# A change to a kernel

A Trainium2 kernel in raw Bass for eight cores. Each change is traced through the code before it is run; then its result is given, and at the end why.

## The inputs

From the reference program:

~~~python
kernel_name = 'mk_early_fusion_d1_tok_img2048_r4_c209aa'
~~~

The reference program's inputs, by name, type and shape, before any split over the cores:

~~~text
x: float32 [8, 192, 64, 2]
txt: float32 [8, 128, 512]
L0_tok_log_dt: float32 [192]
L0_tok_B_ri: float32 [192, 64, 2]
L0_tok_inv_A_real: float32 [192, 64]
L0_tok_A_imag: float32 [192, 64]
L0_attn_Wq: float32 [512, 512]
L0_attn_Wk: float32 [512, 128]
L0_attn_Wv: float32 [512, 128]
L0_attn_Wo: float32 [512, 512]
L0_ffn_w1: float32 [2048, 512]
L0_ffn_b1: float32 [2048]
L0_ffn_w2: float32 [512, 2048]
L0_ffn_b2: float32 [512]
~~~

## The kernel

This version passes the check below. Parts that the changes do not touch are left out, as marked.

~~~python
from contextlib import ExitStack
import numpy as np
import concourse.bass as bass
from concourse import mybir
from concourse.alu_op_type import AluOpType as ALU
ACT = mybir.ActivationFunctionType
AX = mybir.AxisListType
F32 = mybir.dt.float32
BF16 = mybir.dt.bfloat16
I32 = mybir.dt.int32
CORES = 8
P = 128
TOK, TXT, D = 192, 128, 512
SEQ = TOK + TXT
TILES = ((0, P), (P, P), (2 * P, SEQ - 2 * P))
NT = len(TILES)
NS = 64
HEADS, KV, DK = 32, 8, 16
GQ = HEADS // KV
PAIRS = DK // 2
INNER = 2048
KC = D // P
IC = INNER // P
STEP = 32
BLOCKS = D // STEP
# ... lines 26 to 38 left out
NEG = -1.0e30
TINY = 1.0e-37
def spread(ap, axis, n):
    ap = ap.unsqueeze(axis)
    shape = list(ap.shape)
    shape[axis] = n
    return ap.to_broadcast(shape)
class Chain:
    def __init__(self, engine, sem):
        self.engine, self.sem, self.k = engine, sem, 0
    def link(self, ins):
        self.k += 1
        ins.then_inc(self.sem, 1)
    def wait(self, step=None):
        self.engine.wait_ge(self.sem, self.k if step is None else step)
def make_consts():
    pair = np.arange(PAIRS, dtype=np.float32)
    theta = np.float32(1.0) / np.power(np.float32(10000.0), np.float32(2.0) * pair / np.float32(DK)).astype(np.float32)
    ang = (np.arange(SEQ, dtype=np.float32)[:, None] * theta[None, :]).astype(np.float32)
    cos, sin = (np.tile(f(ang).astype(np.float32).T, (P // PAIRS, 1)) for f in (np.cos, np.sin))
    rope = np.stack([cos, sin, sin, cos], axis=1)
    ident = np.eye(P, dtype=np.float32)
    i = np.arange(P)
    hidden = lambda row, col: np.where(col > row, np.float32(NEG), np.float32(0))
    above = hidden(i[:, None], i[None, :])
    above64 = hidden(i[:, None] % 64, i[None, :64])
    below = above.T
    below64 = hidden(i[None, :64], i[:, None] % 64)
    order = np.zeros((P, P), np.float32)
    order[i, i - i % STEP + np.where(i % STEP < HALF, HALF + i % STEP, STEP - 1 - i % STEP)] = 1.0
    lower = (i % (2 * DK) < DK)
    halves = np.stack([lower, ~lower], axis=1).astype(np.float32)
# ... lines 71 to 76 stand in the diff
def lay_out(x, txt, L0_tok_log_dt, L0_tok_B_ri, L0_tok_inv_A_real, L0_tok_A_imag, L0_attn_Wq, L0_attn_Wk, L0_attn_Wv, L0_attn_Wo,
            L0_ffn_w1, L0_ffn_b1, L0_ffn_w2, L0_ffn_b2):
    arr = lambda a: np.asarray(a, dtype=np.float32)
    by_parts = lambda a: arr(a).reshape(GROUPS, 2, STEP, -1).transpose(1, 0, 2, 3).reshape(arr(a).shape)
    modes = lambda a: by_parts(a).reshape(2, TAB, NS).transpose(0, 2, 1).reshape(P, TAB)
    log_dt = np.repeat(by_parts(L0_tok_log_dt).reshape(2, 1, TAB), NS, axis=1).reshape(P, TAB)
    parts = lambda a: [modes(a[..., 0]), modes(a[..., 1])]
    shared = [log_dt, modes(L0_tok_inv_A_real), modes(L0_tok_A_imag)] + parts(arr(L0_tok_B_ri))
    split = lambda w: np.ascontiguousarray(arr(w).reshape(KC, P, -1, PAIRS, 2).transpose(1, 0, 4, 2, 3).reshape(P, KC, 2, -1))
    blocks = lambda w, n: np.ascontiguousarray(arr(w).reshape(n, P, -1).transpose(1, 0, 2))
    by_groups = lambda w: arr(w).reshape(KC, 2, GQ, DK, D).transpose(0, 2, 1, 3, 4).reshape(D, D)
    rope, consts = make_consts()
    padding = np.zeros((2, HEADS * SEQ // 2), np.float32)
    padding[1] = np.full(HEADS * SEQ // 2, 0x3F803F80, np.uint32).view(np.float32)
    same = {
        "rope": rope, "consts": consts, "padding": padding, "wq": split(L0_attn_Wq), "wk": split(L0_attn_Wk),
        "wv": blocks(L0_attn_Wv, KC), "wo": blocks(by_groups(L0_attn_Wo), KC),
        "w1": blocks(arr(L0_ffn_w1).T, KC), "w2": blocks(arr(L0_ffn_w2).T, IC),
        "b1": np.ascontiguousarray(arr(L0_ffn_b1)), "b2": np.ascontiguousarray(arr(L0_ffn_b2)),
    }
    maps = []
    for core in range(CORES):
        own = {"ssm": np.ascontiguousarray(np.stack(shared + parts(arr(x)[core]), axis=1)), "txt": np.ascontiguousarray(arr(txt)[core])}
        maps.append({**same, **own})
    return maps
MAGNITUDE = 0x7FFFFFFF
def state_space(nc, env, ssm_in, X, heads):
    with ExitStack() as ctx:
        sb = lambda n, s, d=F32: ctx.enter_context(nc.sbuf_tensor(n, s, d))
        sem = lambda n: ctx.enter_context(nc.semaphore(n))
        consts = env["consts"]
# ... lines 108 to 113 left out
        S = {n: small[:, j, :] for j, n in enumerate(single)} | {n: wide[:, j] for j, n in enumerate(pairs)}
# ... lines 115 to 124 left out
        V, W = sb("ssm_v", [P, 2, GROUPS, STEP, STEP]), sb("ssm_w", [P, 2, BLOCKS, TAB])
        A, B = sb("ssm_a", [P, 2, NW, TAB]), sb("ssm_b", [P, 2, NW, TAB])
        IDX = 64
        KT = sb("ssm_kt", [GROUPS * STEP, IDX, GROUPS, BLOCKS])
# ... lines 129 to 146 left out
        def tokens_out(half, tile):
            rows = P if tile == 0 else IDX
            cols = slice(half * D // 2, (half + 1) * D // 2)
            return X[0:rows, tile, cols].rearrange("p (c a) -> p c a", a=STEP), psX[half][tile][0:rows]
# ... lines 151 to 164 left out
        def _(act):
# ... lines 166 to 170 left out
            def magnitudes_v(steps):
                for e in steps:
                    a = HALF + e if e < HALF else STEP - 1 - e
                    go(magv[:, e, :], S["ARA"], ACT.Exp, scale=float(a)).then_inc(s_magv, 1)
# ... lines 175 to 177 left out
            go(S["TH"], S["AR"], ACT.Tanh, scale=0.5).then_inc(s_exp, 1)
# ... lines 179 to 181 left out
            for j, c in enumerate(CHV):
                for k in range(c.start, c.stop):
                    go(fv[:, 1, k, :], turns[:, :], ACT.Copy, scale=float(k)).then_inc(s_xv, 1)
# ... lines 185 to 187 left out
            for k in range(NW):
                go(fw[:, 1, k, :], blocks[:, :], ACT.Copy, scale=float(k)).then_inc(s_xw, 1)
# ... lines 190 to 192 left out
            go(S["SH"], turns[:, :], ACT.Sin, scale=TWO_PI / 2).then_inc(s_coefsin, 1)
            go(turned[:, 1, :], S["FF"][:, 0, :], ACT.Sin, scale=TWO_PI).then_inc(s_coefsin, 1)
            go(turned[:, 2, :], S["FF"][:, 1, :], ACT.Sin, scale=-TWO_PI).then_inc(s_coefsin, 1)
            go(turned[:, 0::3, :], S["AA"], ACT.Sin, scale=-TWO_PI, bias=plus).then_inc(s_coefsin, 1)
            act.wait_ge(s_av, 2)
            go(fv[:, 0], fv[:, 0], ACT.Sin, scale=-TWO_PI, bias=plus).then_inc(s_sv, 1)
            go(fv[:, 1], fv[:, 1], ACT.Sin, scale=-TWO_PI).then_inc(s_sv, 1)
            act.wait_ge(s_aw, 1)
            go(fw[:, 2], fw[:, 0], ACT.Sin, scale=TWO_PI, bias=minus).then_inc(s_sw, 1)
            go(fw[:, 1], fw[:, 1], ACT.Sin, scale=-TWO_PI).then_inc(s_sw, 1)
            act.wait_ge(s_sw, 1)
            go(fw[:, 0], fw[:, 0], ACT.Sin, scale=-TWO_PI, bias=plus).then_inc(s_sw, 1)
            magnitudes_v(range(EARLY, STEP))
            for e in range(BLOCKS):
                c = BLOCKS // 2 + e if e < BLOCKS // 2 else BLOCKS - 1 - e
                go(magw[:, e, :], S["ARA"], ACT.Exp, scale=float(STEP * c)).then_inc(s_magw, 1)
            for t, b in BY_ACT:
                act.wait_ge(s_kmm, 2 * b + t + 1)
                to, of = rows_in(t, b)
                nc.scalar.copy(to, of).then_inc(s_kact, 1)
            for half in range(2):
                act.wait_ge(s_kturn, half + 1)
                nc.scalar.copy(*tokens_out(half, 0)).then_inc(s_kx, 1)
        @block.vector
        def _(dve):
# ... lines 218 to 228 left out
            two = lambda x: spread(g(x), 1, 2)
            stats, mv = env["ln_stats"], env["ln_mv"]
            def statistics(t):
                ch.link(nc.vector.bn_stats(stats[:, t, :], X[:, t, :]))
# ... lines 233 to 314 left out
            def wrap(f, r, done):
                nc.vector.scalar_tensor_tensor(out=f, in0=r, scalar=ROUND, in1=f, op0=ALU.subtract, op1=ALU.subtract).then_inc(done, 1)
            def size(to, f, done):
                nc.vector.tensor_scalar(to.bitcast(I32), f.bitcast(I32), MAGNITUDE, None, ALU.bitwise_and).then_inc(done, 1)
# ... lines 319 to 329 left out
            for j, c in enumerate(CHV):
# ... lines 331 to 361 left out
            by = lambda j: spread(S["Q"][:, j], 1, 2 * NW)
# ... lines 363 to 385 left out
            for t, b in BY_DVE:
                dve.wait_ge(s_kmm, 2 * b + t + 1)
                to, of = rows_in(t, b)
                nc.vector.tensor_copy(to, of).then_inc(s_kdve, 1)
# ... lines 390 to 395 left out
        def _(pe):
            pe.wait_ge(s_v, 3 + GROUPS)
            for b, (r0, r1) in enumerate(UNITS):
                pe.wait_ge(s_w, 3 * (b + 1))
                for r in range(r0, r1):
                    for part in range(2):
                        for t in range(2):
                            rows = slice(t * NS, (t + 1) * NS)
                            mm = nc.tensor.matmul(products(t, b)[:, r - r0], V[rows, part, :, :, r].rearrange("p j e -> p (j e)"),
                                                  W[rows, part, :, r::STEP].rearrange("p c j -> p j c"), start=(part == 0), stop=(part == 1))
                            if r == r1 - 1 and part == 1:
                                mm.then_inc(s_kmm, 1)
# ... lines 408 to 410 left out
            for half in range(2):
                for c in range(half * BLOCKS // 2, (half + 1) * BLOCKS // 2):
                    e = c - BLOCKS // 2 if c >= BLOCKS // 2 else BLOCKS - 1 - c
                    for j in range(GROUPS):
                        rows, (tile, p0) = slice(j * STEP, (j + 1) * STEP), divmod(j * IDX, P)
                        mm = nc.tensor.matmul(psX[half][tile][p0:p0 + IDX, c % (BLOCKS // 2), :], KT[rows, :, j, e],
                                              consts[rows, ORDER + j * STEP:ORDER + (j + 1) * STEP], start=True, stop=True)
                mm.then_inc(s_kturn, 1)
            for _ in range(CLOCK):
                nc.tensor.matmul(psK[0][3][:, 0:256], consts[:, 0:P], consts[:, 0:256], start=True, stop=True)
class Heads:
    ROWS = 3 * DK
    def __init__(self, nc, sb, sem, k_rows, q_rows, padding):
        self.nc, self.padding = nc, padding
        self.q = sb("heads_q", [P, HEADS, SEQ], BF16)
        self.k = sb("heads_k", [P, KV, SEQ], BF16)
# ... lines 427 to 431 left out
    def fill(self, engine):
        zeros, ones = self.padding[0:1, :], self.padding[1:2, 0:KV * SEQ // 2]
        fills = ((self.k[32:64, :, :], ones), (self.k[64:P, :, :], zeros[:, 0:KV * SEQ // 2]), (self.q[32:P, :, :], zeros))
        for rows, of in fills:
            flat = rows.rearrange("p h t -> p (h t)").bitcast(F32)
            engine.dma_start(flat, of[0, :].partition_broadcast(flat.shape[0])).then_inc(self.s_fill, 16)
    def more(self, sb):
# ... lines 439 to 441 left out
        self.parts = sb("rope_parts", [P, 3, 2, 2, SEQ], BF16)
    def store_part(self, engine, u, part):
        rows = self.scratch[u][:, part * DK:(part + 1) * DK, :].rearrange("h (c e) t -> h c (e t)", e=2)
        engine.dma_start(rows, self.parts[0:self.rows[u], u, part].rearrange("p e t -> p (e t)")).then_inc(self.s_stored[u], 16)
# ... lines 446 to 452 left out
def project(nc, env, heads, X, signs):
    with ExitStack() as ctx:
        sb = lambda n, s, d=F32: ctx.enter_context(nc.sbuf_tensor(n, s, d))
        sem = lambda n: ctx.enter_context(nc.semaphore(n))
        consts, rope = env["consts"], env["rope"]
        ident = consts[:, 0:P]
        Z, zT = sb("ln1_z", [P, NT, D]), sb("ln1_zt", [P, KC, SEQ])
# ... lines 460 to 462 left out
        products, rot = sb("rope_products", [P, 4, SEQ]), sb("rope_sums", [P, 2, 2, SEQ])
        parts = heads.parts
        psE = [ctx.enter_context(nc.psum_tensor(f"psE{i}", [P, 2, 512], F32)) for i in range(2)]
        psV = ctx.enter_context(nc.psum_tensor("psV", [P, NT, KV, DK], F32))
# ... lines 467 to 470 left out
        psT = [psE[k // 2][:, k % 2, 0:SEQ] for k in range(KC)]
# ... lines 472 to 488 left out
        def _(dve):
            ch = Chain(dve, s_ln)
            ch.link(nc.vector.bn_stats(stats[:, 1, :], X[:, 1, :]))
            ch.wait()
            nc.vector.bn_aggr(mv[:, 1, :], stats[:, 1, :]).then_inc(s_var, 1)
            dve.wait_ge(s_rstd, 1)
            for t in range(NT):
                r = TILES[t][1]
                nc.vector.tensor_scalar(Z[0:r, t, :], X[0:r, t, :], mv[0:r, t, 0:1], rstd[0:r, t:t + 1], ALU.subtract, ALU.mult).then_inc(s_z, 1)
            for k in (1, 3):
                dve.wait_ge(s_zt, k + 1)
                nc.vector.tensor_copy(zT[:, k, :], psT[k]).then_inc(s_zout, 1)
            for u, (rows, _, _) in enumerate(UNITS):
                dve.wait_ge(s_qk, u + 1)
                dve.wait_ge(env["s_rope"], 16)
                if u == 0:
                    for j in range(4):
                        half = slice((j % 2) * rows, (j % 2 + 1) * rows)
                        nc.vector.tensor_tensor(products[0:rows, j, :], psE[0][half, 0, 0:SEQ], rope[half, j, :], ALU.mult).then_inc(s_prod, 1)
                else:
                    for j in range(2):
                        nc.vector.tensor_tensor(products[:, 2 * j:2 * j + 2, :], psE[u % 2][:, :, 0:SEQ], rope[:, 2 * j:2 * j + 2, :],
                                                ALU.mult).then_inc(s_prod, 1)
                dve.wait_ge(s_prod, 2 * u + 4)
                nc.vector.tensor_tensor(rot[0:rows, u % 2, 0, :], products[0:rows, 0, :], products[0:rows, 1, :], ALU.subtract).then_inc(s_rot, 1)
                nc.vector.tensor_tensor(rot[0:rows, u % 2, 1, :], products[0:rows, 2, :], products[0:rows, 3, :], ALU.add).then_inc(s_rot, 1)
                for eo in range(2):
                    dve.wait_ge(s_rot, 2 * u + eo + 1)
                    dve.wait_ge(s_hi, 2 * u + eo + 1)
# ... lines 518 to 523 stand in the diff
            pool.wait_ge(s_var, 1)
            nc.gpsimd.tensor_tensor(var[:, :], mv[:, :, 1], power[:, 1, :], ALU.add).then_inc(s_var, 1)
            pool.wait_ge(s_var, 2)
            nc.gpsimd.tensor_tensor(rstd[:, :], var[:, :], power[:, 0, :], ALU.pow).then_inc(s_rstd, 1)
            halves = lambda a: a.rearrange("p (j h d) -> p j h d", h=2, d=DK)
            for odd in range(2):
                ones = slice(DK * (1 - odd), DK * (1 - odd) + DK)
                nc.gpsimd.memset(heads.v[:, :, odd::2, ones], 1.0)
                nc.gpsimd.memset(heads.v_last[:, odd::2, ones], 1.0)
                nc.gpsimd.tensor_copy(halves(heads.swap[:, :])[:, :, odd, :], halves(ident)[:, :, 1 - odd, :])
        @block.scalar
        def _(act):
# ... lines 536 to 541 stand in the diff
            for u, (rows, _, _) in enumerate(UNITS):
                for i in range(signs.DURING_PROJECTION[u]):
                    chunk = sum(signs.DURING_PROJECTION[:u]) + i
                    signs.sign(act, chunk)
                    signs.size(act, chunk)
                for eo in range(2):
                    act.wait_ge(s_rot, 2 * u + eo + 1)
                    nc.scalar.copy(parts[0:rows, u, 0, eo], rot[0:rows, u % 2, eo]).then_inc(s_hi, 1)
            nc.scalar.activation(warm[:, :], ident[:, 0:1], ACT.Exp)
            act.wait_ge(s_v, 1)
            for odd in range(2):
                values = slice(DK * odd, DK * odd + DK)
                nc.scalar.copy(heads.v[:, :, odd::2, values], psV[:, 0:2, odd::2])
                nc.scalar.copy(heads.v_last[:, odd::2, values], psV[:, 2, odd::2])
        @block.tensor
        def _(pe):
            pe.wait_ge(env["s_attn_w"], 64)
            for _ in range(CLOCK):
                nc.tensor.matmul(psV[:, 0].rearrange("p g d -> p (g d)"), ident, consts[:, 0:KV * DK], start=True, stop=True)
            for t, (t0, r) in enumerate(TILES):
                pe.wait_ge(s_z, t + 1)
                for k in range(KC):
                    mm = nc.tensor.transpose(psT[k][:, t0:t0 + r], Z[0:r, t, k * P:(k + 1) * P], ident[0:r, 0:r])
                    if t == NT - 1:
                        mm.then_inc(s_zt, 1)
            pe.wait_ge(s_zout, KC)
            for u, (rows, name, c0) in enumerate(UNITS):
                if u == 2:
                    pe.wait_ge(s_prod, 4)
                if u == 0:
                    for k in range(KC):
                        for eo in range(2):
                            mm = nc.tensor.matmul(psE[0][eo * rows:(eo + 1) * rows, 0, 0:SEQ], env[name][:, k, eo, :], zT[:, k, :],
                                                  start=(k == 0), stop=(k == KC - 1))
                else:
                    for eo in range(2):
                        for k in range(KC):
                            mm = nc.tensor.matmul(psE[u % 2][:, eo, 0:SEQ], env[name][:, k, eo, c0:c0 + P], zT[:, k, :],
                                                  start=(k == 0), stop=(k == KC - 1))
                mm.then_inc(s_qk, 1)
            for t, (t0, r, p0) in enumerate(((0, P, 0), (P, P, 0), (2 * P, 64, 0), (2 * P, 64, 64))):
                for k in range(KC):
                    mm = nc.tensor.matmul(psV[p0:p0 + r, min(t, 2)].rearrange("p g d -> p (g d)"), zT[:, k, t0:t0 + r], env["wv"][:, k, :],
                                          start=(k == 0), stop=(k == KC - 1))
            mm.then_inc(s_v, 1)
def project_heads(nc, env, k, done=None, tiles=range(NT)):
    for t in tiles:
        t0, r = TILES[t]
        for p0 in range(0, P, r):
            mm = nc.tensor.matmul(env["banks"][t][p0:p0 + r, :], env["att"][:, k, t0:t0 + r], env["wo"][:, k, :], start=(k == 0), stop=(k == KC - 1))
        if done is not None:
            mm.then_inc(done, 1)
def attention(nc, env, heads, X, signs):
    with ExitStack() as ctx:
# ... lines 596 to 602 stand in the diff
        mx, mx2 = sb("mx", [P, 2, HEADS]), sb("mx2", [P, HEADS // 2])
        mh, mh2 = sb("mh", [P, KV, 2, 2, GQ], BF16), sb("mh2", [P, KV, 2, 2], BF16)
        mT, mT2 = sb("mT", [2 * GQ, KV, 2 * P], BF16), sb("mT2", [GQ, KV, P], BF16)
        prob = sb("prob", [P, 2, 2 * GQ, 512])
        warm = sb("gelu_table", [P, 1])
        prob2 = sb("prob2", [P, KC, 4, 64])
        num, den, rden = sb("num", [P, SEQ]), sb("den", [P, SEQ]), sb("rden", [P, SEQ])
        odd_num, odd_den = sb("odd_num", [P, SEQ]), sb("odd_den", [P, SEQ])
        att = env["att"]
        RING, psM = NT, env["banks"]
        psS = [ctx.enter_context(nc.psum_tensor(f"psS{i}", [P, 512], F32)) for i in range(RING)]
        psW = [ctx.enter_context(nc.psum_tensor(f"psW{i}", [P, 512], F32)) for i in range(2)]
        s_use, s_free, s_split, s_mh = sem("s_small_bank_full"), sem("s_small_bank_free"), sem("s_split"), sem("s_max_parts")
        s_mrow, s_kk, s_exp, s_part = [sem(f"s_max_rows{i}") for i in range(KV)], sem("s_scores"), sem("s_exp"), sem("s_max_high")
        s_keep = sem("s_causal")
        s_nd, s_odd, s_den, s_num, s_swap, s_rden, s_att = (
            sem(n) for n in ("s_weighted", "s_odd_part", "s_den", "s_num", "s_den_in_place", "s_rden", "s_att"))
        block = ctx.enter_context(nc.Block())
        UNITS, LATER = 5, SEQ - P
        uses, tiles, AHEAD = [], [], 3
        for g in range(-AHEAD, KV):
            m = g + AHEAD
            for unit in range(UNITS):
                if m < KV:
                    uses.append(("max", m, unit))
                if unit == 1 and 0 <= m - 1 < KV:
                    uses.append(("turn", m - 1))
            if g >= 0:
                tiles += [("head", GQ * g + h) for h in range(GQ)]
                if g % 2:
                    tiles.append(("last", g // 2))
        EVEN_WEIGHTED, ODD_WEIGHTED, ODD_PART, JOIN, IN_PLACE, INVERT, NORMALISE, PROJECT = 4, 0, 1, (1, 0), (1, 1), ((1, 2), (1, 3)), (1, 4), (0, 1, 2)
        TAIL = ["weighted", (1, 0), "in place", (1, 1), (2, 0), (3, 0)]
        SPANS = (slice(0, P), slice(P, SEQ))
        number = {what: n for n, what in enumerate(uses)}
        place = {what: n for n, what in enumerate(tiles)}
        @block.sync
        def _(sp):
            heads.load(sp, 2)
            for g in range(KV):
                sp.wait_ge(s_free, number[("turn", g)] + 1)
                rows = q[R:RM, GQ * g:GQ * g + GQ]
                sp.dma_start(rows[:, :, 0:2 * P], mT[:, g, :]).then_inc(s_mrow[g], 16)
                sp.dma_start(rows[:, :, 2 * P:SEQ].rearrange("r (u e) t -> r u e t", e=2), mT2[:, g, :].rearrange("p (e t) -> p e t", e=2)).then_inc(s_mrow[g], 16)
            b1_in, b2_in = env["bias_in"]
            sp.dma_start(env["b1"][:, :], b1_in.partition_broadcast(P)).then_inc(env["s_bias"], 16)
            sp.dma_start(env["b2"][:, :], b2_in.partition_broadcast(P)).then_inc(env["s_bias"], 16)
            for half in range(2):
                rows, c = slice(half * P // 2, (half + 1) * P // 2), half * INNER // 2
                sp.dma_start(env["b1_halves"][rows, :], b1_in[c:c + INNER // 2].partition_broadcast(P // 2)).then_inc(env["s_bias"], 16)
            for g in range(KV):
                sp.wait_ge(s_mrow[g], 32)
        @block.tensor
        def _(pe):
            def bank(*what):
                n = number[what]
                if n >= RING:
                    pe.wait_ge(s_free, n - RING + 1)
                return psM[n % RING]
            def score_bank(*what):
                n = place[what]
                if n >= RING:
                    pe.wait_ge(s_exp, n - RING + 1)
                return psS[n % RING]
            def maxima(g, unit):
                o = bank("max", g, unit)
                qr, k = q, kk
# ... lines 670 to 685 stand in the diff
                o = bank("turn", g)[:, :].bitcast(BF16)
                nc.tensor.transpose(o[0:GQ, 2 * P:3 * P], mh2[:, g].rearrange("p r u -> p (r u)"), identb[:, :])
                for t in range(2):
                    mm = nc.tensor.transpose(o[0:2 * GQ, t * P:(t + 1) * P], mh[:, g, t].rearrange("p r h -> p (r h)"), identb[:, :])
                mm.then_inc(s_use, 1)
            def scores(head):
                g = head // GQ
                if head % GQ == 0:
                    pe.wait_ge(s_mrow[g], 32)
                o = score_bank("head", head)
                nc.tensor.matmul(o[:, 0:LATER], kk[:, g, P:2 * P], q[:, head, P:SEQ], start=True, stop=False, skip_group_check=True)
                nc.tensor.matmul(o[:, LATER:512], kk[:, g, 0:P], q[:, head, :], start=False, stop=True, skip_group_check=True).then_inc(s_kk, 1)
            def last_scores(m):
                o = score_bank("last", m)[:, 0:256].rearrange("p (j t) -> p j t", j=4)
                nc.tensor.matmul(o, identb[:, :], spread(hideT2, 1, 4), start=True, stop=False, skip_group_check=True)
                for j in range(4):
                    for h in range(2):
                        head = 2 * GQ * m + 2 * j + h
                        mm = nc.tensor.matmul(o[64 * h:64 * h + 64, j, :], kk[:, head // GQ, 2 * P:SEQ], q[:, head, 2 * P:SEQ],
                                              start=False, stop=(j == 3), skip_group_check=True)
                mm.then_inc(s_kk, 1)
            def weighted(g):
                m, odd = g // 2, g % 2
                pe.wait_ge(s_keep, GQ * g + GQ)
                if m:
                    pe.wait_ge(s_rden, 2 * m) if odd else pe.wait_ge(s_num, m)
                o = psW[odd]
                for part in range(2):
                    c, cols = (slice(0, SEQ), slice(LATER, 512)) if part == 0 else (slice(P, SEQ), slice(0, LATER))
                    for h in range(GQ):
                        nc.tensor.matmul(o[32 * h:32 * h + 32, c], heads.v[:, part, g, :], prob[:, m % 2, GQ * odd + h, cols],
                                         start=(part == 0), stop=False, skip_group_check=True)
            def weighted_last(g):
# ... lines 719 to 721 left out
                for h in range(GQ):
                    half = slice(64 * (h % 2), 64 * (h % 2) + 64)
                    mm = nc.tensor.matmul(o[32 * h:32 * h + 32, 2 * P:SEQ], heads.v_last[half, g, :], prob2[half, m, 2 * odd + h // 2, :],
                                          start=False, stop=True, skip_group_check=True)
                mm.then_inc(s_nd, 1)
            def sums_in_place(m):
                pe.wait_ge(s_den, m + 1)
                pe.wait_ge(s_odd, 2 * m + 2)
                nc.tensor.matmul(psW[1][:, 0:SEQ], heads.swap[:, :], den[:, :], start=True, stop=True).then_inc(s_swap, 1)
            for g in range(-AHEAD, KV):
# ... lines 732 to 734 left out
                for unit in range(UNITS):
                    if m < KV:
                        maxima(m, unit)
                    if g >= 0 and unit < GQ:
                        scores(GQ * g + unit)
# ... lines 740 to 767 left out
        def _(act):
# ... lines 769 to 776 left out
            def odd_part(m):
                act.wait_ge(s_nd, 2 * m + 2)
                for n, (to, mask, read) in enumerate(((odd_den, lower, s_den), (odd_num, upper, s_num))):
                    if m:
                        act.wait_ge(read, m)
                    nc.scalar.activation(to[:, :], psW[1][:, 0:SEQ], ACT.Copy, scale=mask).then_inc(s_odd, 1)
            for n, (what, i) in enumerate(tiles):
                act.wait_ge(s_kk, n + 1)
                o = psS[n % RING]
                if what == "head":
                    g = i // GQ
                    if g >= 4 and i % (2 * GQ) == 0:
                        act.wait_ge(s_nd, g - 2)
                    nc.scalar.activation(prob[:, (g // 2) % 2, i % (2 * GQ), :], o[:, :], ACT.Exp, scale=DK ** -0.5).then_inc(s_exp, 1)
                else:
                    nc.scalar.activation(prob2[:, i].rearrange("p j t -> p (j t)"), o[:, 0:256], ACT.Exp, scale=DK ** -0.5).then_inc(s_exp, 1)
                if what == "head" and i // GQ >= 2 and i % (2 * GQ) == ODD_PART:
                    odd_part(i // (2 * GQ) - 1)
                chunk = first + EARLY + n // LOAD_EVERY
                if n % LOAD_EVERY == 0 and chunk < signs.CHUNKS:
                    signs.load(act, chunk)
                for j, after in enumerate(MADE_AFTER):
                    if after == n:
                        made = first + EARLY + j // 2
                        signs.size(act, made) if j % 2 else signs.sign(act, made)
            odd_part(KC - 1)
            act.wait_ge(s_exp, len(tiles))
            nc.scalar.activation(warm[:, :], consts[:, 0:1], ACT.Gelu)
        @block.vector
        def _(dve):
            ch = Chain(dve, s_split)
            def maxima(g, unit):
                n = number[("max", g, unit)]
# ... lines 810 to 821 stand in the diff
                n = number[("turn", g)]
                dve.wait_ge(s_use, n + 1)
                o = psM[n % RING][:, :].bitcast(BF16)
                ch.link(nc.vector.tensor_copy(mT2[:, g, :], o[0:GQ, 2 * P:3 * P]))
                ch.wait()
                nc.vector.tensor_copy(mT[:, g, :], o[0:2 * GQ, 0:2 * P]).then_inc(s_free, 1)
            def join(m):
                stt = nc.vector.scalar_tensor_tensor
                even = psW[0][:, 0:SEQ]
                dve.wait_ge(s_nd, 2 * m + 1)
                dve.wait_ge(s_odd, 2 * m + 1)
                if m:
                    dve.wait_ge(s_swap, m)
                stt(out=den[:, :], in0=even, scalar=upper, in1=odd_den[:, :], op0=ALU.mult, op1=ALU.add).then_inc(s_den, 1)
                dve.wait_ge(s_odd, 2 * m + 2)
                if m:
                    dve.wait_ge(s_att, 2 * m)
                stt(out=num[:, :], in0=even, scalar=lower, in1=odd_num[:, :], op0=ALU.mult, op1=ALU.add).then_inc(s_num, 1)
            def invert(m, span):
                dve.wait_ge(s_swap, m + 1)
                c = SPANS[span]
                nc.vector.reciprocal(rden[:, c], psW[1][:, c]).then_inc(s_rden, 1)
            def normalise(m, span):
                dve.wait_ge(s_rden, 2 * m + span + 1)
                dve.wait_ge(s_num, m + 1)
                c = SPANS[span]
                nc.vector.tensor_tensor(att[:, m, c], num[:, c], rden[:, c], ALU.mult).then_inc(s_att, 1)
            for g in range(-AHEAD, KV):
# ... lines 850 to 869 left out
        def _(pool):
            select = nc.gpsimd.affine_select
            def max_parts(g):
                h, u = slice(GQ * g, GQ * g + GQ), slice(2 * g, 2 * g + 2)
                pool.wait_ge(s_free, number[("max", g, UNITS - 1)] + 1)
                nc.gpsimd.tensor_copy(mh[:, g, :, 0, :], mx[:, :, h]).then_inc(s_part, 1)
                nc.gpsimd.tensor_copy(mh2[:, g, 0, :], mx2[:, u]).then_inc(s_part, 1)
                pool.wait_ge(s_part, 2 * g + 2)
                nc.gpsimd.tensor_tensor(mh[:, g, :, 1, :], mx[:, :, h], mh[:, g, :, 0, :], ALU.subtract).then_inc(s_mh, 1)
                nc.gpsimd.tensor_tensor(mh2[:, g, 1, :], mx2[:, u], mh2[:, g, 0, :], ALU.subtract).then_inc(s_mh, 1)
            def causal(head):
                pool.wait_ge(s_exp, place[("head", head)] + 1)
                own = prob[:, (head // (2 * GQ)) % 2, head % (2 * GQ), 0:2 * LATER].rearrange("p (t c) -> p t c", t=2)[:, :, 0:P]
                select(own, own, [[0, 2], [1, P]], ALU.is_ge, 0.0, base=0, channel_multiplier=-1).then_inc(s_keep, 1)
            for g in range(-AHEAD, KV):
                if g >= 0:
                    for h in range(GQ - 1):
                        causal(GQ * g + h)
                if g + AHEAD < KV:
                    max_parts(g + AHEAD)
                if g >= 0:
                    causal(GQ * g + GQ - 1)
class Signs:
# ... lines 893 to 914 left out
    def size(self, act, i):
        act.wait_ge(self.s_sign, i + 1)
        w, half = self.stage[:, i % self.RING, :], self.CHUNKS // 2
        self.nc.scalar.activation(w, w, ACT.Abs, accum_out=self.sizes[:, i // half, i % half:i % half + 1]).then_inc(self.s_size, 1)
# ... lines 919 to 927 left out
def feed_forward(nc, env, signs, X, out):
    QUARTERS = (4, 4, 2)
# ... lines 930 to 940 left out
    HALF_ROWS = P // 2
    OUT_COLUMNS = [slice(0, D)] * (NT - 1) + [slice(0, D // 2)]
    with ExitStack() as ctx:
        sb = lambda n, s, d=F32: ctx.enter_context(nc.sbuf_tensor(n, s, d))
        sem = lambda n: ctx.enter_context(nc.semaphore(n))
        ident, b1, b2, mv, numbers = env["consts"][:, 0:P], env["b1"], env["b2"], env["ln_mv"], env["numbers"]
# ... lines 947 to 959 left out
        psY = [ctx.enter_context(nc.psum_tensor("psY", [P, 512], F32)), psH[2], psH[3]]
# ... lines 961 to 969 left out
        number = {what: u for u, what in enumerate(turns)}
        by_vector = [("inner", 0, q) for parts in BY_VECTOR.values() for q in parts]
# ... lines 972 to 980 left out
        def _(sp):
            for n, (t0, r) in enumerate(TILES):
# ... lines 983 to 988 left out
        def _(dve):
            stats = env["ln_stats"]
            def residual(n):
                dve.wait_ge(s_wo, n + 1)
                nc.vector.tensor_tensor(X[:, n, :], psP[n][:, :], X[:, n, :], ALU.add).then_inc(s_res, 1)
            def statistics(n):
                dve.wait_ge(s_res, n + 1)
                nc.vector.bn_stats(stats[:, n, :], X[:, n, :]).then_inc(s_stat, 1)
# ... lines 997 to 999 left out
            def center(n):
                dve.wait_ge(s_mv, n + 1)
                nc.vector.tensor_scalar(z[:, n, :], X[:, n, :], mv[:, n, 0:1], None, ALU.subtract).then_inc(s_center, 1)
            def largest_input(n):
                dve.wait_ge(s_minus, n) if n else dve.wait_ge(s_center, 1)
                nc.vector.tensor_reduce(az[:, n:n + 1], z[:, n, :], AX.X, ALU.max, apply_absolute_value=True).then_inc(s_az, 1)
# ... lines 1006 to 1019 left out
            def largest(n, q):
                dve.wait_ge(s_gelu, FIRST[n] + q + 1)
                nc.vector.tensor_reduce(ag4[:, n, q:q + 1], g[:, n, columns(n, q)], AX.X, ALU.max, apply_absolute_value=True).then_inc(s_agp, 1)
            def of_row(n):
                parts = QUARTERS[n]
                whole = n < NT - 1
                peak, squares = (ag[:, n:n + 1], ss[:, n:n + 1]) if whole else (own[:, 0:1], own[:, 1:2])
                done = s_ag if whole else s_half
                dve.wait_ge(s_agp, FIRST[n + 1])
                nc.vector.tensor_reduce(peak, ag4[:, n, 0:parts], AX.X, ALU.max).then_inc(done, 1)
                dve.wait_ge(s_sq, FIRST[n + 1])
                nc.vector.tensor_reduce(squares, ss4[:, n, 0:parts], AX.X, ALU.add).then_inc(done, 1)
# ... lines 1032 to 1051 left out
            def weights_total(layer):
                dve.wait_ge(signs.s_size, (layer + 1) * signs.CHUNKS // 2)
                nc.vector.tensor_reduce(total[:, layer:layer + 1], signs.sizes[:, layer, :], AX.X, ALU.add).then_inc(s_total, 1)
# ... lines 1055 to 1077 left out
            for u, (n, q) in enumerate(INNER_PARTS):
# ... lines 1079 to 1099 left out
        def _(pool):
            tt = nc.gpsimd.tensor_tensor
            ch = Chain(pool, s_p)
            def link(ins):
                ch.link(ins)
                ch.wait()
            ts = nc.gpsimd.tensor_scalar
            def limit(n, sc, size):
                of = lambda j: sc[:, j, n:n + 1]
                link(ts(of(PEAK), size[:, n:n + 1], TINY, 1.0 / numbers.LEVELS, ALU.max, ALU.mult))
                link(tt(of(INVERSE), of(PEAK), numbers.invert[:, 0:1], ALU.pow))
            def factor(n, sc, done):
                of = lambda j: sc[:, j, n:n + 1]
                ts(of(FACTOR), of(NORM), numbers.LEVELS / numbers.QUANT, of(INVERSE), ALU.mult, ALU.min).then_inc(done, 1)
            def step_size(n, sc, size, out_scale, layer, done):
                of = lambda j: sc[:, j, n:n + 1]
                link(tt(of(PEAK), size[:, n:n + 1], of(NORM), ALU.mult))
                link(ts(of(STEP_SIZE), of(PEAK), numbers.QUANT, 1.0 / numbers.LEVELS, ALU.max, ALU.mult))
                pool.wait_ge(s_means, layer + 1)
                tt(out_scale[:, n:n + 1], of(STEP_SIZE), wm[:, layer:layer + 1], ALU.mult).then_inc(done, 1)
# ... lines 1120 to 1131 left out
            for n in range(NT - 1):
                tt(hb[:, n, :], X[:, n, :], b2[:, :], ALU.add).then_inc(s_hb, 1)
            for half in range(2):
                rows, c = slice(half * HALF_ROWS, (half + 1) * HALF_ROWS), slice(half * D // 2, (half + 1) * D // 2)
                pool.wait_ge(s_hb, NT - 1 + half)
                tt(hb[rows, NT - 1, 0:D // 2], X[rows, NT - 1, c], b2[rows, c], ALU.add).then_inc(s_hb, 1)
# ... lines 1138 to 1150 left out
        def _(act):
            def turned_in(n):
# ... lines 1153 to 1155 left out
                nc.scalar.activation(xq[:, n, :, :], psG[u % RING], ACT.Copy, bias=-sign * ROUND, scale=sign).then_inc(s_out[0], 1)
            def minus_centered(n):
                act.wait_ge(s_mv, n + 1)
                nc.scalar.activation(z[:, n, :], X[:, n, :], ACT.Identity, bias=mv[:, n, 0:1], scale=-1.0).then_inc(s_minus, 1)
# ... lines 1160 to 1163 left out
            def squares(n, q):
# ... lines 1165 to 1168 left out
                nc.scalar.activation(junk[:, :], g[:, n, columns(n, q)], ACT.Square, accum_out=ss4[:, n, q:q + 1]).then_inc(s_sq, 1)
# ... lines 1170 to 1181 left out
            for u, (n, q) in enumerate(INNER_PARTS):
# ... lines 1183 to 1197 left out
        def _(pe):
# ... lines 1199 to 1206 left out
            def turn_in(n):
                pe.wait_ge(s_q1, n) if n else pe.wait_ge(s_q1v, 1)
                o = bank("in", n, 0)
                for k in range(KC):
                    mm = nc.tensor.transpose(o[:, k, :], z[:, n, k * P:(k + 1) * P], ident)
                mm.then_inc(s_turn, 1)
            def first_layer(n, q):
# ... lines 1214 to 1219 left out
                for k in range(KC):
                    if n < NT - 1:
                        mm = nc.tensor.matmul(o[:, :], xq[:, n, k, :], signs.w1[:, k, q * 512:(q + 1) * 512], start=(k == 0), stop=(k == KC - 1))
                    else:
                        for half in range(2):
                            rows, c = slice(half * HALF_ROWS, (half + 1) * HALF_ROWS), half * INNER // 2 + q * 512
                            mm = nc.tensor.matmul(o[rows, :], xq[:, n, k, rows], signs.w1[:, k, c:c + 512], start=(k == 0), stop=(k == KC - 1))
                mm.then_inc(s_f1, 1)
            def turn(n, q):
# ... lines 1229 to 1233 left out
                for c in range(KC):
                    mm = nc.tensor.transpose(o[:, c, :], g[:, n, (KC * q + c) * P:(KC * q + c + 1) * P], ident)
                mm.then_inc(s_turn, 1)
            def second_layer(n, q):
# ... lines 1238 to 1243 left out
                for c in range(KC * q, KC * q + KC):
                    if n < NT - 1:
                        mm = nc.tensor.matmul(psY[n][:, :], gq[:, n, c, :], signs.w2[:, c, :], start=(c == 0), stop=(c == last))
                    else:
                        for half in range(2):
                            for part in range(2):
                                rows, w = slice(part * HALF_ROWS, (part + 1) * HALF_ROWS), signs.w2[:, half * IC // 2 + c, part * D // 2:(part + 1) * D // 2]
                                mm = nc.tensor.matmul(psY[n][rows, 0:D // 2], gq[:, n, c, half * HALF_ROWS:(half + 1) * HALF_ROWS], w,
                                                      start=(c == 0 and half == 0), stop=(c == last and half == 1))
                if q == QUARTERS[n] - 1:
                    mm.then_inc(s_f2, 1)
            def weights_mean(layer):
                pe.wait_ge(s_total, layer + 1)
                nc.tensor.matmul(psY[0][:, layer:layer + 1], numbers.ones[:, :], total[:, layer:layer + 1], start=True, stop=True).then_inc(s_mean, 1)
            weights_mean(0)
            for t, k in ((1, 2), (1, 3), (2, 1), (2, 2), (2, 3)):
                project_heads(nc, env, k, s_wo if k == KC - 1 else None, tiles=(t,))
            keep_clock(CLOCK[0])
            turn_in(0)
            keep_clock(CLOCK[1])
            for n in range(NT):
                for q in range(QUARTERS[n]):
                    first_layer(n, q)
                    if n == 1 and q == 0:
                        weights_mean(1)
                    if (n, q) in TURN_IN:
                        turn_in(TURN_IN.index((n, q)) + 1)
            for u, part in enumerate(INNER_PARTS):
                for ahead in INNER_PARTS[AHEAD[u - 1] if u else 0:AHEAD[u]]:
                    turn(*ahead)
                second_layer(*part)
def build(nc, ssm, txt, rope_in, consts_in, padding, wq, wk, wv, wo, w1, w2, b1, b2, out):
    with ExitStack() as ctx:
        sb = lambda n, s, d=F32: ctx.enter_context(nc.sbuf_tensor(n, s, d))
# ... lines 1278 to 1284 stand in the diff
            env[name] = sem(name)
        env["ln_stats"], env["ln_mv"] = sb("ln_stats", [P, NT, 6]), sb("ln_mv", [P, NT, 2])
        env["numbers"] = Numbers(nc, sb, sem)
        def loads_early(sp):
            sp.dma_start(consts[:, :], consts_in).then_inc(env["s_consts"], 16)
        def loads_late(sp):
            sp.dma_start(X[TOK - P:P, 1, :], txt[0:2 * P - TOK, :]).then_inc(env["s_txt"], 16)
            for p0 in (0, P // 2):
                sp.dma_start(X[p0:p0 + SEQ - 2 * P, 2, :], txt[2 * P - TOK:TXT, :]).then_inc(env["s_txt"], 16)
            sp.dma_start(rope[:, :, :], rope_in).then_inc(env["s_rope"], 16)
            for name, w in (("wk", wk), ("wq", wq), ("wv", wv), ("wo", wo)):
                dst = env[name]
                sp.dma_start(dst if len(w.shape) != len(dst.shape) else dst[tuple(slice(None) for _ in w.shape)], w).then_inc(env["s_attn_w"], 16)
        env["loads_early"], env["loads_late"] = loads_early, loads_late
        heads = Heads(nc, sb, sem, nc.dram_tensor("k_rows", (KV, 2 * DK, SEQ), BF16).ap(), nc.dram_tensor("q_rows", (HEADS, 2 * DK, SEQ), BF16).ap(), padding)
        state_space(nc, env, ssm, X, heads)
        signs = Signs(nc, sb, sem, w1, w2)
        env["b1"], env["b2"], env["b1_halves"] = sb("b1_rows", [P, INNER]), sb("b2_rows", [P, D]), sb("b1_halves", [P, INNER // 2])
        env["att"] = sb("att", [P, KC, SEQ])
        env["banks"] = [ctx.enter_context(nc.psum_tensor(f"psP{i}", [P, 512], F32)) for i in range(NT)]
        env["s_bias"], env["s_wo"] = sem("s_bias"), sem("s_projected")
        env["bias_in"] = (b1, b2)
        with ExitStack() as of_heads:
            heads.more(lambda n, s, d=F32: of_heads.enter_context(nc.sbuf_tensor(n, s, d)))
            project(nc, env, heads, X, signs)
            attention(nc, env, heads, X, signs)
        feed_forward(nc, env, signs, X, out)
_NAMES = ("ssm", "txt", "rope", "consts", "padding", "wq", "wk", "wv", "wo", "w1", "w2", "b1", "b2")
def kernel(**inputs):
# ... lines 1314 to 1317 left out
    args = [nc.dram_tensor("in_" + n, maps[0][n].shape, F32, kind="ExternalInput").ap() for n in _NAMES]
    args.append(nc.dram_tensor("out", (SEQ, D), F32, kind="ExternalOutput").ap())
# ... lines 1320 to 1323 left out
~~~

## The check

Each version is built for the chip and then run in the instruction-level simulator with its race detector on. The run must end, and the outputs must be finite and agree with the reference within bounds. A version can fail by a data race, a semaphore race, a deadlock, NaN or inf, wrong values, a read of memory that it has not written, or a refusal by the build. The simulator fills memory that was never written with NaN and refuses most reads of bytes that still belong to an earlier tile.

## Change 1, to the kernel above

~~~diff
--- before.py
+++ after.py
@@ -71,6 +71,7 @@
     masks = np.concatenate([ident, above, above64, below, below64, order, halves], axis=1)
     return np.ascontiguousarray(rope.astype(np.float32)), np.ascontiguousarray(masks.astype(np.float32))
 MASKS = P + 2 * (P + 64)
+LATEST = 2 * P
 ORDER = MASKS
 HALVES = ORDER + P
 CONSTS = HALVES + 2
@@ -518,6 +519,8 @@
                     nc.vector.tensor_tensor(parts[0:rows, u, 1, eo], rot[0:rows, u % 2, eo], parts[0:rows, u, 0, eo], ALU.subtract).then_inc(s_lo, 1)
         @block.gpsimd
         def _(pool):
+            nc.gpsimd.memset(env["keys"][:, 0:P], 0.0)
+            nc.gpsimd.memset(env["keys"][:, LATEST:LATEST + 2 * P], 0.0)
             nc.gpsimd.memset(power[:, 0, :], -0.5).then_inc(s_power, 1)
             nc.gpsimd.memset(power[:, 1, :], 1e-5).then_inc(s_power, 1)
             pool.wait_ge(s_power, 2)
@@ -536,6 +539,8 @@
             act.wait_ge(env["s_consts"], 16)
             nc.scalar.copy(env["identb"][:, :], ident)
             nc.scalar.copy(env["maskb"][:, :], consts[:, P:MASKS])
+            nc.scalar.copy(env["keys"][:, P:LATEST], consts[:, P:2 * P])
+            nc.scalar.copy(env["keys"][:, LATEST + 2 * P:LATEST + SEQ], consts[:, 2 * P:2 * P + 64])
             for k in (0, 2):
                 act.wait_ge(s_zt, k + 1)
                 nc.scalar.copy(zT[:, k, :], psT[k]).then_inc(s_zout, 1)
@@ -596,7 +601,8 @@
         sb = lambda n, s, d=F32: ctx.enter_context(nc.sbuf_tensor(n, s, d))
         sem = lambda n: ctx.enter_context(nc.semaphore(n))
         consts, maskb, identb = env["consts"], env["maskb"], env["identb"]
-        hide, hide2, hideT, hideT2 = maskb[:, 0:P], maskb[:, P:P + 64], maskb[:, P + 64:2 * P + 64], maskb[:, 2 * P + 64:3 * P]
+        hideT2 = maskb[:, 2 * P + 64:3 * P]
+        keys = env["keys"]
         q, kk = heads.q, heads.k
         lower, upper = consts[:, HALVES:HALVES + 1], consts[:, HALVES + 1:HALVES + 2]
         R, RM = heads.ROWS, heads.ROWS + 2
@@ -670,16 +676,13 @@
                 head = GQ * g + 2 * ((unit - 1) % 2)
                 if unit == 0:
                     for h in range(GQ):
-                        nc.tensor.matmul(o[:, h * P:(h + 1) * P], qr[:, GQ * g + h, 0:P], k[:, g, 0:P], start=(h == 0), stop=False, skip_group_check=True)
-                    mm = nc.tensor.matmul(o[:, :].rearrange("p (h k) -> p h k", h=GQ), identb[:, :], spread(hide, 1, GQ), start=False, stop=True, skip_group_check=True)
+                        mm = nc.tensor.matmul(o[:, h * P:(h + 1) * P], qr[:, GQ * g + h, 0:P], k[:, g, 0:P], start=True, stop=True)
                 elif unit < 3:
                     for h in range(2):
-                        nc.tensor.matmul(o[:, h * 2 * P:(h + 1) * 2 * P], qr[:, head + h, P:2 * P], k[:, g, 0:2 * P], start=(h == 0), stop=False, skip_group_check=True)
-                    mm = nc.tensor.matmul(o[:, :].rearrange("p (h k) -> p h k", h=2)[:, :, P:2 * P], identb[:, :], spread(hide, 1, 2), start=False, stop=True, skip_group_check=True)
+                        mm = nc.tensor.matmul(o[:, h * 2 * P:(h + 1) * 2 * P], qr[:, head + h, P:2 * P], k[:, g, 0:2 * P], start=True, stop=True)
                 else:
-                    nc.tensor.matmul(o[:, 2 * P:SEQ], identb[:, :], hide2, start=True, stop=False, skip_group_check=True)
                     for h in range(2):
-                        mm = nc.tensor.matmul(o[64 * h:64 * h + 64, 0:SEQ], qr[:, head + h, 2 * P:SEQ], k[:, g, :], start=False, stop=(h == 1), skip_group_check=True)
+                        mm = nc.tensor.matmul(o[64 * h:64 * h + 64, 0:SEQ], qr[:, head + h, 2 * P:SEQ], k[:, g, :], start=True, stop=True)
                 mm.then_inc(s_use, 1)
             def turn(g):
                 pe.wait_ge(s_mh, 2 * g + 2)
@@ -810,12 +813,15 @@
                 dve.wait_ge(s_use, n + 1)
                 o, h = psM[n % RING], GQ * g + 2 * ((unit - 1) % 2)
                 if unit == 0:
-                    to, of = mx[:, 0, GQ * g:GQ * g + GQ], o[:, :].rearrange("p (h k) -> p h k", h=GQ)
+                    parts = [(mx[:, 0, GQ * g + j:GQ * g + j + 1], o[:, j * P:(j + 1) * P], keys[:, P:LATEST]) for j in range(GQ)]
                 elif unit < 3:
-                    to, of = mx[:, 1, h:h + 2], o[:, :].rearrange("p (h k) -> p h k", h=2)
+                    parts = [(mx[:, 1, h + j:h + j + 1], o[:, j * 2 * P:(j + 1) * 2 * P], keys[:, 0:LATEST]) for j in range(2)]
                 else:
-                    to, of = mx2[:, h // 2:h // 2 + 1], o[:, 0:SEQ]
-                done(nc.vector.tensor_reduce(to, of, AX.X, ALU.max, negate=True), n)
+                    parts = [(mx2[:, h // 2:h // 2 + 1], o[:, 0:SEQ], keys[:, LATEST:LATEST + SEQ])]
+                for to, of, mask in parts:
+                    ins = nc.vector.tensor_tensor_reduce(out=of, in0=of, in1=mask, scale=-1.0, scalar=-NEG,
+                                                         op0=ALU.add, op1=ALU.min, accum_out=to)
+                done(ins, n)
             def done(ins, n):
                 ins.then_inc(s_free, 1)
             def turned(g):
@@ -1278,7 +1284,7 @@
         sem = lambda n: ctx.enter_context(nc.semaphore(n))
         X = sb("X", [P, NT, D])
         consts, rope = sb("consts", [P, CONSTS]), sb("rope", [P, 4, SEQ])
-        env = {"consts": consts, "rope": rope, "identb": sb("identb", [P, P], BF16), "maskb": sb("maskb", [P, MASKS - P], BF16)}
+        env = {"consts": consts, "rope": rope, "identb": sb("identb", [P, P], BF16), "maskb": sb("maskb", [P, MASKS - P], BF16), "keys": sb("key_masks", [P, LATEST + SEQ], BF16)}
         for name, w in (("wq", wq), ("wk", wk), ("wv", wv), ("wo", wo)):
             env[name] = sb("sb_" + name, list(w.shape))
         for name in ("s_consts", "s_txt", "s_attn_w", "s_rope"):
~~~

### Trace

1. The hunks, in order.
 - Constants: `LATEST = 2 * P` = 256 is a new name.
 - `project`, Pool: two memsets of `env["keys"]`, columns 0:128 and 256:512, placed before the `power` memsets.
 - `project`, ACT: two copies into `keys`, columns 128:256 and 512:576.
 - `attention` names: `hide`, `hide2` and `hideT` go; `hideT2` stays; `keys` is bound.
 - PE `maxima`: the mask matmuls go, and each score matmul becomes `start=True, stop=True`. Banks `psM` and semaphores `s_use`, `s_free` are touched.
 - DVE `maxima`: one `tensor_reduce` becomes 4, 2 or 1 `tensor_tensor_reduce`, in place on PSUM, with `accum_out` into `mx` or `mx2`. `done` is called once, on the last.
 - `build`: `key_masks` [128, 576] bf16, 1152 bytes per partition.

2. Does `keys` hold the right masks? `make_consts` concatenates ident (0:128), above (128:256), above64 (256:320). The ACT copies take `consts[:, P:2 * P]` = above into 128:256, and `consts[:, 2 * P:2 * P + 64]` = above64 into 512:576. The memsets cover 0:128 and 256:512. Together 0:576 is covered once, with no overlap between Pool and ACT. -1e30 is representable in bf16 to the precision a mask needs. No byte is left unwritten.

3. Are those bytes ready when DVE reads them? The four writers carry no increment. DVE reads them in the `Block` of `attention`, while they are written in the `Block` of `project`. `identb`, copied by ACT two lines above the new ones with no increment, is read by PE in `attention` under the same arrangement, as are the `heads.v` memsets of Pool. The ACT copies also follow `act.wait_ge(env["s_consts"], 16)`. The hand-over is the boundary between two blocks, and it serves the new writers in the same way.

4. Do the mask slices match the scores? Unit 0: queries 0:128, keys 0:128, four heads of 128 columns, mask `keys[:, 128:256]` = above. Units 1 and 2: queries 128:256, keys 0:256, mask `keys[:, 0:256]` = zeros then above. Units 3 and 4: two heads at partitions 0:64 and 64:128, 320 columns, mask `keys[:, 256:576]` = 256 zeros and above64, whose row index is taken modulo 64. Shapes agree at 128, 256 and 320.

5. Are the separate `start=True` matmuls safe in one bank? The Trainium skill's PSUM page states that a first matmul clears bits over the bank, not data. Each output range is now written by exactly one matmul and nothing accumulates onto it later, so a cleared bit costs nothing. The full-width mask matmul is gone; for unit 3 both halves of partitions are still written over 0:320, and DVE reads 0:320 only.

6. Values and operands. With the sum of score and mask scaled by -1 and reduced by min from 1e30, the result is the negated maximum, which is what `negate=True` gave. A hidden element becomes about +1e30 and never wins. `in0` is PSUM fp32, `in1` SBUF bf16, the output PSUM fp32: one PSUM tensor input and a 4-byte write, both legal for DVE. The exact order in which the builder applies `scale` is not printed.

7. Now the signalling. The loop is `for to, of, mask in parts: ins = nc.vector.tensor_tensor_reduce(...)`, followed by `done(ins, n)`, whose body is `ins.then_inc(s_free, 1)`. For unit 0 four instructions are issued, and only the fourth increments. Before, one instruction per unit covered all the scores of the unit.

8. First trip with numbers. `uses` begins max(0,0)..max(0,4) as n = 0..4; `RING` is 3. For n = 0, DVE works on bank 0: columns 0:128, 128:256, 256:384, 384:512, writing `mx[:, 0, 0]` to `mx[:, 0, 3]`. `s_free` goes to 1 on the fourth. PE at n = 3 runs `pe.wait_ge(s_free, n - RING + 1)` = 1, then writes bank 0, columns 0:320. Those are columns read and written in place by instructions 1, 2 and 3, none of which increments anything.

9. Does a later increment on the same engine cover the first three? The skill's PSUM page calls VectorE's queue strict FIFO, which is issue. In-order completion is stated for MATMULs. The VectorE page says the flush between ops is not a data-visibility fence and that an instruction which is not held starts earlier. All four start at partition 0 with the same memories, so nothing printed holds them. No completion order follows.

10. How does the existing code treat the same shape? `turned` issues two DVE copies to disjoint outputs: `ch.link(...mT2...)`, then `ch.wait()`, then the copy of `mT` with `then_inc(s_free, 1)`. The wait serves no read of `mT2` by the second copy; it makes the single `s_free` increment stand for both. The two `rot` writes, `s_prod`, and the Pool pairs on `s_part` and `s_mh` all increment per instruction. Only PE groups signal on the last. The new loop has neither a chain wait nor per-instruction increments.

11. Middle and last trips. n = 1 (unit 1, bank 1, two instructions): the first covers columns 0:256 unsignalled, and PE at n = 4 waits `s_free` >= 2 and writes 0:320 of bank 1. Units 3 and 4 have a single instruction and stay covered. For g = 7 the same gap recurs.

12. The second reader: `max_parts` waits `s_free` >= `number[("max", g, 4)] + 1`, 5 for g = 0, then copies `mx[:, :, 0:4]`. Columns 0, 1, 2 of `mx[:, 0]` and 0, 2 of `mx[:, 1]` come from unsignalled instructions. This is the same gap, on SBUF.

13. Deadlock and semaphore counts: still one `s_free` increment per use, so every threshold is reachable. Space: 1152 bytes more; the total cannot be formed from the printed lines.

14. Weighing. Masks, shapes and counts hold. The fault met first would be PE's reuse of bank 0 at n = 3 against the first three DVE instructions of unit 0, with the Pool read of `mx` behind it. The forecast is a data race, with some doubt because the detector might credit DVE with completing in order.

Verdict before the run: it fails with a data race (chance of passing: 30 in 100).

### Result

The version passed the check. It also gave the right result on a Trainium2 chip.

## Why change 1 passed

A near version failed with a data race:

~~~text
RaceCondition: Single-core race (core 0)
WRITE(seen) without proper synchronization with prior op WRITE(seen) which is DVE instruction #131, but this WRITE is only synchronized with DVE instructions through #130.
Prior Instruction I-1472 : DVE TENSOR_TENSOR_REDUCE_ADD_MIN wait:S[s_small_bank_full]>=1 out=[dt.bfloat16@seen_set:[[1280, 128], [1, 128]], dt.float32@mx_set:[[64, 128], [1, 1]]] in=[dt.float32@psP0_set:[[512, 128], [1, 128]], dt.bfloat16@key_masks_set+128:[[576, 128], [1, 128]], 1000000000000000000000000000000, -1] isa_opcode=174 verify=True op_name=TENSOR_TENSOR_REDUCE_ADD_MIN rd1_en=True subdim=0 shape=CustomDveShape.TTSS imm2=0.0 row=1 perf_max=0 stateful=False 
[cut]
~~~

From that version to this one:

~~~diff
--- before.py
+++ after.py
@@ -612,5 +612,4 @@
         prob = sb("prob", [P, 2, 2 * GQ, 512])
         warm = sb("gelu_table", [P, 1])
-        seen = sb("seen", [P, 4, SEQ], BF16)
         prob2 = sb("prob2", [P, KC, 4, 64])
         num, den, rden = sb("num", [P, SEQ]), sb("den", [P, SEQ]), sb("rden", [P, SEQ])
@@ -820,6 +819,6 @@
                 else:
                     parts = [(mx2[:, h // 2:h // 2 + 1], o[:, 0:SEQ], keys[:, LATEST:LATEST + SEQ])]
-                for j, (to, of, mask) in enumerate(parts):
-                    ins = nc.vector.tensor_tensor_reduce(out=seen[:, j, 0:of.shape[1]], in0=of, in1=mask, scale=-1.0, scalar=-NEG,
+                for to, of, mask in parts:
+                    ins = nc.vector.tensor_tensor_reduce(out=of, in0=of, in1=mask, scale=-1.0, scalar=-NEG,
                                                          op0=ALU.add, op1=ALU.min, accum_out=to)
                 done(ins, n)
~~~

The change could most easily break at scratch reuse: each reduce also writes an elementwise output, and the next unit's reduces need not wait for the unit's one increment from `done(ins, n)`. In this version each reduce writes `out=of`, the PSUM slice it read. That bank returns to DVE only through PE: `pe.wait_ge(s_free, n - RING + 1)`, then PE's `s_use`, then `dve.wait_ge(s_use, n + 1)`. For bank 0, n = 3 waits for `s_free` >= 1, set by unit 0's fourth reduce. The detector counts DVE instructions as a prefix ("through #130"), so that increment covers the three before it. `max_parts` is covered likewise by its wait for 5.

The near version wrote `seen[:, j, ...]` instead, which PE never touches. The message names the prior write: #131, row 0 of `seen`, bank `psP0`, first `mx` column, which is unit 0's first reduce. The later write is cut; likely it is unit 1's first reduce into row 0. Its `s_use` wait for 2 comes from PE's n = 1, which needs no `s_free`, so nothing before that write waits on #131 or on any other reduce of unit 0. An increment on each reduce would not have mended this without a wait for it. Same-queue order did not excuse that overwrite. The deciding rule is read from the message and this pass; the Trainium skill's VectorE page, giving no data fence between neighbouring ops, agrees.

The trace in hindsight. Step 9 goes wrong in its last sentence: "No completion order follows." It took the warning about a DVE op touching a neighbour's data without a semaphore and applied it to another engine that waits on a later DVE increment. These are different cases: the second needs only that earlier reduces have finished when the fourth signals, on a queue the PSUM page calls strict FIFO with increments fired at completion. That page does not state DVE completion order in so many words; the pass shows the detector accepts it, and the chip run gave the right result.

Step 10 leaned on `ch.wait()` in `turned` as proof that per-instruction signals are required; a conservative wait proves no such thing. Steps 11 and 12 repeat step 9, so neither the bank reuse nor the `mx` read is a fault here. Their counts (2 at n = 4, 5 for g = 0) are right. The data race forecast in step 14 falls with step 9. No step asked what orders the in-place DVE write against the next DVE write to that bank; `bank` and `s_use` answer it.

To carry over. When one DVE instruction becomes several with only the last signalling, a wait by another engine on that last increment covers the group in the detector. Check instead any scratch that later DVE instructions overwrite, and find the wait chain that passes through the group's increment.
